# A change to a kernel

A Trainium2 kernel in Tile for eight cores. Each change is traced through the code before it is run; then its result is given, and at the end why.

## The inputs

From the reference program:

~~~python
kernel_name = 'mk_flamingo_gated_d1_seqx_r4_421739'
~~~

The reference program's inputs, by name, type and shape, before any split over the cores:

~~~text
x: bfloat16 [2, 1024, 256]
ctx_1024: bfloat16 [2, 77, 256]
fside_BxS2_0: bfloat16 [2, 77]
g_xattn: bfloat16 [1]
g_ffn: bfloat16 [1]
L0_xattn_Wq: bfloat16 [256, 1024]
L0_xattn_Wk: bfloat16 [256, 1024]
L0_xattn_Wv: bfloat16 [256, 1024]
L0_xattn_Wo: bfloat16 [1024, 256]
L0_ffn_wr: bfloat16 [256, 8]
L0_ffn_br: bfloat16 [8]
L0_ffn_w1: bfloat16 [8, 256, 1024]
L0_ffn_b1: bfloat16 [8, 1024]
L0_ffn_w2: bfloat16 [8, 1024, 256]
L0_ffn_b2: bfloat16 [8, 256]
~~~

## The kernel

This version passes the check below.

~~~python
from contextlib import ExitStack
import concourse.bass as bass
from concourse import mybir
from concourse.libnrt import CoreAddress, get_dma_mask_from_physical
from concourse.masks import make_identity
from concourse.replica_groups import logical_to_physical_core_id
F32 = mybir.dt.float32
BF = mybir.dt.bfloat16
I32 = mybir.dt.int32
F16 = mybir.dt.float16
U32 = mybir.dt.uint32
ALU = mybir.AluOpType
ACT = mybir.ActivationFunctionType
AX = mybir.AxisListType
EPS = 1e-5
def input_shard_spec():
    return {
        "x": ("core_a", ("core_b", "hbm"), None),
        "ctx_1024": ("core_a", None, None),
        "fside_BxS2_0": ("core_a", None),
        "L0_xattn_Wv": (None, ("core_b", "hbm")),
    }
def kernel(tc, ins, outs):
    nc = tc.nc
    x = ins["x"][0]
    ctx = ins["ctx_1024"][0]
    S = 77
    with tc.sbuf_pool(name="sb", bufs=1) as sb, tc.psum_pool(name="ps", bufs=8) as ps, tc.manual_schedule():
        uid = [0]
        def T(shape, dt, name):
            return sb.tile(shape, dt, name=name)
        zz = T([128, 256], BF, "zz")
        def PB(dt=F32, warm=0):
            uid[0] += 1
            p = ps.tile([128, 512 if dt == F32 else 1024], dt, name=f"ps{uid[0]}", tag="ps")
            o = p[:].bitcast(F32) if dt == BF else p[:]
            for _ in range(warm):
                nc.tensor.matmul(o[:, 0:256], lhsT=zz[:, 0:128], rhs=zz[:], start=True, stop=True)
            return p
        def fill(n):
            PB(F32, n)
        xb = T([128, 2, 256], BF, "xb")
        cb = T([S, 256], BF, "cb")
        Wq = T([128, 2, 1024], BF, "Wq")
        Wk = T([128, 2, 1024], BF, "Wk")
        Wv = T([128, 2, 256], BF, "Wv")
        Wo = T([128, 8, 256], BF, "Wo")
        W1 = T([128, 8, 2, 1024], BF, "W1")
        W2K = [(0, 6), (6, 7), (7, 8)]
        W2 = [T([128, 8, k1 - k0, 256], BF, f"W2{k0}") for k0, k1 in W2K]
        wr = T([128, 2, 8], BF, "wr")
        br = T([128, 8], F32, "br")
        row = T([1, 96], BF, "row")
        b1 = T([8, 1024], BF, "b1")
        b2 = T([8, 256], BF, "b2")
        wkv = ins["L0_xattn_Wk"].rearrange("(k p) f -> p k f", p=128)
        wqv = ins["L0_xattn_Wq"].rearrange("(k p) f -> p k f", p=128)
        nc.sync.dma_start(out=xb[:], in_=x.rearrange("(t p) f -> p t f", p=128))
        nc.scalar.dma_start(out=Wk[:, :, 0:512], in_=wkv[:, :, 0:512])
        nc.sync.dma_start(out=cb[:], in_=ctx)
        nc.scalar.dma_start(out=Wq[:, :, 0:512], in_=wqv[:, :, 0:512])
        nc.sync.dma_start(out=Wk[:, :, 512:1024], in_=wkv[:, :, 512:1024])
        nc.sync.dma_start(out=Wq[:, :, 512:1024], in_=wqv[:, :, 512:1024])
        nc.scalar.preload_act_table(ACT.Exp)
        nc.sync.dma_start(out=row[:, 16:16 + S], in_=ins["fside_BxS2_0"][:, :])
        nc.sync.dma_start(out=Wv[:], in_=ins["L0_xattn_Wv"].rearrange("(k p) f -> p k f", p=128))
        nc.sync.dma_start(out=Wo[:], in_=ins["L0_xattn_Wo"].rearrange("(j p) f -> p j f", p=128))
        small = [
            [(wr[:], ins["L0_ffn_wr"].rearrange("(p k) e -> p k e", k=2))],
            [(row[:, 0:1], ins["g_xattn"][None, :]), (row[:, 1:2], ins["g_ffn"][None, :])],
            [(row[:, 2:10], ins["L0_ffn_br"][None, :])],
            [(b1[:], ins["L0_ffn_b1"][:, :])],
            [(b2[:], ins["L0_ffn_b2"][:, :])],
        ]
        def load_w1(e, hold=None, k0=0, k1=2):
            if hold:
                hold(out=W1[0:1, e, k0, 0:2], in_=zz[0:1, 0:2])
            nc.sync.dma_start(out=W1[:, e, k0:k1], in_=ins["L0_ffn_w1"][e].rearrange("(k p) f -> p k f", p=128)[:, k0:k1])
            for dst, src in small[e] if k1 == 2 and e < len(small) else []:
                nc.sync.dma_start(out=dst, in_=src)
        w2v = ins["L0_ffn_w2"].rearrange("e (k p) h -> p e k h", p=128)
        def load_w2():
            for e in range(8):
                nc.sync.dma_start(out=W2[0][:, e], in_=w2v[:, e, 0:6])
            for k, e0, e1 in ((6, 0, 4), (7, 0, 4), (6, 4, 8), (7, 4, 6), (7, 6, 8)):
                nc.sync.dma_start(out=W2[k - 5][:, e0:e1, 0], in_=w2v[:, e0:e1, k])
        pieces = [(i, h) for i in range(2) for h in range(2)]
        every = [T([64, 7, 256], BF, f"every{i}{h}") for i, h in pieces]
        nc.vector.memset(zz[:], 0.0)
        ident = T([128, 128], BF, "ident")
        make_identity(nc, ident[:])
        mhalf = T([128, 2], F32, "mhalf")
        nc.vector.memset(mhalf[:], -0.5)
        nmx = [T([128, 128], BF, f"nmx{i}") for i in range(2)]
        for t in nmx:
            nc.vector.memset(t[:], 0.0)
        vm = T([S, 4, 65], BF, "vm")
        nc.vector.memset(vm[:, :, 64:65], 1.0)
        vall = T([S, 4, 4, 65], BF, "vall")
        ones = T([128, 128], BF, "ones")
        nc.vector.memset(ones[:], 1.0)
        selb = T([128, 8 * S], BF, "selb")
        nc.vector.memset(selb[:], 0.0)
        sel = selb[:].rearrange("p (h s) -> p h s", s=S)
        nc.gpsimd.memset(every[0][:].bitcast(F32), 0.0)
        nc.gpsimd.memset(every[1][:].bitcast(F32), 0.0)
        nc.gpsimd.memset(every[3][:, 4:7].bitcast(F32), 0.0)
        nc.vector.memset(every[2][:], 0.0)
        nc.vector.memset(every[3][:, 0:4], 0.0)
        mv1 = [T([128, 2], F32, f"mv1{i}") for i in range(2)]
        st1 = [T([128, 6], F32, f"st1{i}") for i in range(2)]
        rs1 = [T([128, 1], F32, f"rs1{i}") for i in range(2)]
        ve1 = [T([128, 1], F32, f"ve1{i}") for i in range(2)]
        for i in range(2):
            nc.vector.bn_stats(out=st1[i][:], in_=xb[:, i])
            nc.vector.bn_aggr(out=mv1[i][:], in_=st1[i][:])
            nc.vector.tensor_scalar(out=ve1[i][:], in0=mv1[i][:, 1:2], scalar1=EPS, scalar2=None, op0=ALU.add)
            nc.gpsimd.tensor_tensor(out=rs1[i][:], in0=ve1[i][:], in1=mhalf[:, 0:1], op=ALU.pow)
            if i == 0:
                stack = ExitStack()
                cc = stack.enter_context(tc.collective(replica_groups=[list(range(8))], shared_outs=[vall[:]] + [t[:] for t in every], sems=5))
        for s in range(2):
            v = sel[64 * s:64 * s + 64]
            nc.gpsimd.affine_select(out=v, in_=v, pattern=[[-1, 8], [0, S]], compare_op=ALU.not_equal, fill=1.0, base=0, channel_multiplier=1)
        triU = T([128, 128], BF, "triU")
        iota = T([128, 8, 64], F16, "iota")
        iota8 = T([128, 8], F32, "iota8")
        base = T([128, 2, 8], BF, "base")
        iotaO = T([128, 64], F16, "iotaO")
        thr = T([128, 3, 8], F32, "thr")
        sid = T([128, 5], F32, "sid")
        identh = T([128, 128], F16, "identh")
        identf = T([128, 128], F32, "identf")
        wrf = T([128, 2, 8], F32, "wrf")
        def later():
            nc.gpsimd.memset(triU[:], 1.0)
            nc.gpsimd.affine_select(out=triU[:], in_=triU[:], pattern=[[1, 128]], compare_op=ALU.is_gt, fill=0.0, base=0, channel_multiplier=-1)
            nc.gpsimd.iota(iota[:], [[256, 8], [1, 64]], base=0, channel_multiplier=0, allow_small_or_imprecise_dtypes=True)
            nc.gpsimd.iota(iota8[:], [[1, 8]], base=0, channel_multiplier=0, allow_small_or_imprecise_dtypes=True)
            nc.gpsimd.iota(base[:], [[0, 2], [2, 8]], base=0, channel_multiplier=0, allow_small_or_imprecise_dtypes=True)
            nc.gpsimd.iota(iotaO[:], [[1, 64]], base=64, channel_multiplier=0, allow_small_or_imprecise_dtypes=True)
            nc.gpsimd.iota(thr[:], [[64, 3], [0, 8]], base=64, channel_multiplier=0, allow_small_or_imprecise_dtypes=True)
            nc.gpsimd.iota(sid[:, 0:4], [[512, 4]], base=0, channel_multiplier=1, allow_small_or_imprecise_dtypes=True)
            nc.gpsimd.iota(sid[:, 4:5], [[0, 1]], base=64, channel_multiplier=1, allow_small_or_imprecise_dtypes=True)
            nc.gpsimd.tensor_scalar(out=sid[64:128, 0:4], in0=sid[64:128, 0:4], scalar1=192.0, scalar2=None, op0=ALU.add)
            nc.gpsimd.tensor_scalar(out=sid[64:128, 4:5], in0=sid[64:128, 4:5], scalar1=-64.0, scalar2=None, op0=ALU.add)
            nc.gpsimd.tensor_copy(out=identh[:], in_=ident[:])
            nc.gpsimd.tensor_copy(out=identf[:], in_=ident[:])
            nc.gpsimd.tensor_copy(out=wrf[:], in_=wr[:])
        xn = [T([128, 256], BF, f"xn{i}") for i in range(2)]
        xnT = [T([128, 2, 128], BF, f"xnT{i}") for i in range(2)]
        cT = T([128, 2, S], BF, "cT")
        qT = {(i, a): T([128, 4, 128], BF, f"qT{i}{a}") for i in range(2) for a in range(2)}
        kT = [T([128, 4, S], BF, f"kT{b}") for b in range(2)]
        indf = T([S, 1], F32, "indf")
        tg = T([128, 2], F32, "tg")
        pc = PB(BF, 14)
        for k in range(2):
            nc.tensor.transpose(pc[:, k * 80:k * 80 + S], cb[:, k * 128:(k + 1) * 128], ident[0:S, 0:S])
        nc.scalar.copy(out=cT[:], in_=pc[:, 0:160].rearrange("p (k s) -> p k s", k=2)[:, :, 0:S])
        def ln1(i):
            nc.vector.tensor_scalar(out=xn[i][:], in0=xb[:, i], scalar1=mv1[i][:, 0:1], scalar2=rs1[i][:], op0=ALU.subtract, op1=ALU.mult)
            px = PB(BF)
            for k in range(2):
                nc.tensor.transpose(px[:, k * 128:k * 128 + 128], xn[i][:, k * 128:(k + 1) * 128], ident[:])
            nc.vector.tensor_copy(out=xnT[i][:], in_=px[:, 0:256].rearrange("p (k t) -> p k t", k=2))
        def kproj(b):
            p = PB()
            for j in range(4):
                for k in range(2):
                    nc.tensor.matmul(p[:, j * S:j * S + S], lhsT=Wk[:, k, (4 * b + j) * 128:(4 * b + j + 1) * 128], rhs=cT[:, k, :], start=(k == 0), stop=(k == 1))
            nc.scalar.copy(out=kT[b][:].rearrange("p j s -> p (j s)"), in_=p[:, 0:4 * S])
        def qproj(i, a):
            p = PB()
            for j in range(4):
                for k in range(2):
                    nc.tensor.matmul(p[:, j * 128:j * 128 + 128], lhsT=Wq[:, k, (4 * a + j) * 128:(4 * a + j + 1) * 128], rhs=xnT[i][:, k, :], start=(k == 0), stop=(k == 1))
            nc.scalar.copy(out=qT[i, a][:].rearrange("p j t -> p (j t)"), in_=p[:])
        def vproj():
            pi = PB()
            nc.tensor.matmul(pi[0:S, 0:1], lhsT=row[:, 16:16 + S], rhs=ones[0:1, 0:1], start=True, stop=True)
            p = PB()
            for k in range(2):
                nc.tensor.matmul(p[0:S, 0:256], lhsT=cT[:, k, :], rhs=Wv[:, k, :], start=(k == 0), stop=(k == 1))
            nc.scalar.copy(out=indf[:], in_=pi[0:S, 0:1])
            nc.scalar.activation(vm[:, :, 0:64], p[0:S, 0:256].rearrange("p (h d) -> p h d", d=64), ACT.Copy, scale=indf[:])
            for arm in tc.SwitchCoreId([mybir.EngineType.Pool], n=128):
                q = arm.logical % 4
                total = 0
                for r in range(4):
                    peer = logical_to_physical_core_id(arm.logical - q + r)
                    to = CoreAddress.from_physical(peer)
                    cc.remote_dma(vall[:, q], vm[:], remote_sem=cc.sems[4], pid=to.pnc, routing_id=to.rid, dma_engine_mask=get_dma_mask_from_physical(arm.pa.phys, peer))
                    total += bin(get_dma_mask_from_physical(peer, arm.pa.phys)).count("1")
                cc.wait_inc(cc.sems[4], total, acquire=[vall[:]])
            later()
        def q_of(i, a, jj, s):
            return qT[i, a][64 * s:64 * s + 64, jj, :]
        def k_of(a, jj, s):
            return kT[a][64 * s:64 * s + 64, jj, :]
        nmT = [T([128, 128], BF, f"nmT{i}") for i in range(2)]
        def rowmax(i, a, w=0):
            p = [PB(), PB(F32, w)]
            for jj in range(4):
                for s in range(2):
                    nc.tensor.matmul(p[s][:, jj * S:jj * S + S], lhsT=q_of(i, a, jj, s), rhs=k_of(a, jj, s), start=True, stop=True)
            for s in range(2):
                nc.vector.tensor_reduce(out=nmx[i][:, 64 * s + 4 * a:64 * s + 4 * a + 4], in_=p[s][:, 0:4 * S].rearrange("p (j s) -> p j s", s=S), axis=AX.X, op=ALU.max, negate=True)
        def nmt(i, w=0):
            pt = PB(BF, w)
            nc.tensor.transpose(pt[:, 0:128], nmx[i][:], ident[:])
            nc.scalar.copy(out=nmT[i][:], in_=pt[:, 0:128])
        pT = {(i, a, s): T([S, 4, 128], BF, f"pT{i}{a}{s}") for i in range(2) for a in range(2) for s in range(2)}
        psc = {}
        def score(i, a, w=0):
            psc[i, a] = p = [PB(), PB(F32, w)]
            for jj in range(4):
                for s in range(2):
                    nc.tensor.matmul(p[s][0:S, jj * 128:jj * 128 + 128], lhsT=k_of(a, jj, s), rhs=q_of(i, a, jj, s), start=(jj == 0), stop=False)
        def expo(i, a):
            p = psc[i, a]
            for jj in range(4):
                for s in range(2):
                    r = slice(64 * s, 64 * s + 64)
                    nc.tensor.matmul(p[s][0:S, jj * 128:jj * 128 + 128], lhsT=sel[r, 4 * a + jj, :], rhs=nmT[i][r, :], start=False, stop=(jj == 3))
            for s in range(2):
                nc.scalar.activation(pT[i, a, s][:].rearrange("p j t -> p (j t)"), p[s][0:S], ACT.Exp, scale=0.125)
        cx = {(i, a): T([128, 4, 2, 64], BF, f"cx{i}{a}") for i in range(2) for a in range(2)}
        rc = {(i, a, s): T([128, 4], F32, f"rc{i}{a}{s}") for i in range(2) for a in range(2) for s in range(2)}
        cxT = {(i, a): [T([128, 4, 128], BF, f"cxT{i}{a}")] for i in range(2) for a in range(2)}
        cxT[1, 1] = [T([128, 2, 128], BF, f"cxT11{m}") for m in range(2)]
        x2 = [T([128, 256], F32, f"x2{i}") for i in range(2)]
        def pv(i, a):
            p = [PB(), PB()]
            for s in range(2):
                for jj in range(4):
                    nc.tensor.matmul(p[s][:, jj * 65:jj * 65 + 65], lhsT=pT[i, a, s][:, jj, :], rhs=vall[:, 2 * a + jj // 2, 2 * (jj % 2) + s, :], start=True, stop=True)
            v = [p[s][:, 0:260].rearrange("p (h d) -> p h d", d=65) for s in range(2)]
            for s in range(2):
                nc.vector.reciprocal(out=rc[i, a, s][:], in_=v[s][:, :, 64])
            for s in range(2):
                nc.vector.tensor_tensor(out=cx[i, a][:, :, s, :], in0=v[s][:, :, 0:64], in1=rc[i, a, s][:, :, None].to_broadcast([128, 4, 64]), op=ALU.mult)
        def cxt(i, a):
            n = len(cxT[i, a])
            for m, t in enumerate(cxT[i, a]):
                pt = PB(BF)
                for j in range(4 // n):
                    nc.tensor.transpose(pt[:, j * 128:(j + 1) * 128], cx[i, a][:, 4 // n * m + j].rearrange("p s d -> p (s d)"), ident[:])
                copy = nc.vector.tensor_copy if m or i + a == 0 else nc.scalar.copy
                copy(out=t[:].rearrange("p j t -> p (j t)"), in_=pt[:, 0:512 // n])
        def pair(shape, dt, name):
            return [T(shape, dt, f"{name}{i}") for i in range(2)]
        mv, st, rs, ve = T([128, 2, 2], F32, "mv"), pair([128, 6], F32, "st"), T([128, 2], F32, "rs"), T([128, 2], F32, "ve")
        nm, nmr = T([128, 2], F32, "nm"), T([128, 2], F32, "nmr")
        ctr, sc, m8 = pair([128, 8], F32, "ctr"), pair([128, 8], F32, "sc"), pair([128, 8], F32, "m8")
        i8, oh, jk, code = pair([128, 8], U32, "i8"), pair([128, 8], BF, "oh"), pair([128, 8], F32, "jk"), pair([128, 1], F32, "code")
        xn2, P = pair([128, 256], BF, "xn2_"), [pair([128, 256], BF, f"P{i}h") for i in range(2)]
        x2T = pair([128, 2, 128], F32, "x2T")
        ncs = T([128, 8], F32, "ncs")
        pw, pu, pc2 = {}, {}, {}
        ohT = T([8, 256], BF, "ohT")
        def wo(i, a):
            if a == 0:
                pw[i] = PB()
            for j in range(4):
                nc.tensor.matmul(pw[i][:, 0:256], lhsT=cxT[i, a][j * len(cxT[i, a]) // 4][:, j % (4 // len(cxT[i, a]))], rhs=Wo[:, 4 * a + j, :], start=(a == 0 and j == 0), stop=(a == 1 and j == 3))
        def wo_out(i):
            nc.vector.scalar_tensor_tensor(out=x2[i][:], in0=pw[i][:, 0:256], scalar=tg[:, 0:1], in1=xb[:, i], op0=ALU.mult, op1=ALU.add)
        def ln2(i, step):
            if step == 0:
                nc.vector.bn_stats(out=st[i][:], in_=x2[i][:])
            else:
                nc.vector.bn_aggr(out=mv[:, i], in_=st[i][:])
        def route_t(i):
            pt = PB()
            for k in range(2):
                nc.tensor.transpose(pt[:, k * 128:(k + 1) * 128], x2[i][:].rearrange("t (p k) -> t k p", k=2)[:, k], identf[:])
            nc.scalar.copy(out=x2T[i][:].rearrange("p k t -> p (k t)"), in_=pt[:, 0:256])
        def route_u(i):
            pu[i] = u = PB()
            for k in range(2):
                nc.tensor.matmul(u[:, 0:8], lhsT=x2T[i][:, k], rhs=wrf[:, k, :], start=(k == 0), stop=(k == 1))
        def xnorm(i):
            nc.gpsimd.tensor_scalar(out=xn2[i][:], in0=x2[i][:], scalar1=rs[:, i:i + 1], scalar2=nmr[:, i:i + 1], op0=ALU.mult, op1=ALU.add)
        def pick(i, step):
            if step == 0:
                nc.vector.scalar_tensor_tensor(out=ctr[i][:], in0=ncs[:], scalar=mv[:, i, 0:1], in1=pu[i][:, 0:8], op0=ALU.mult, op1=ALU.add)
            elif step == 1:
                nc.vector.scalar_tensor_tensor(out=sc[i][:], in0=ctr[i][:], scalar=rs[:, i:i + 1], in1=br[:], op0=ALU.mult, op1=ALU.add)
            elif step == 2:
                nc.vector.max(out=m8[i][:], in_=sc[i][:])
            elif step == 3:
                nc.vector.max_index(out=i8[i][:], in_max=m8[i][:], in_values=sc[i][:])
            else:
                nc.vector.tensor_scalar(out=oh[i][:], in0=iota8[:], scalar1=i8[i][:, 0:1], scalar2=None, op0=ALU.is_equal)
        def route_c(i):
            pc2[i] = c = PB()
            nc.tensor.matmul(c[:, 0:8], lhsT=ones[:], rhs=base[:, 0], start=True, stop=False)
            if i:
                nc.tensor.matmul(c[:, 0:8], lhsT=ones[:], rhs=oh[0][:], start=False, stop=False)
            nc.tensor.matmul(c[:, 0:8], lhsT=triU[:], rhs=oh[i][:], start=False, stop=True)
        def slot(i, step):
            if step == 0:
                nc.vector.scalar_tensor_tensor(out=jk[i][:], in0=pc2[i][:, 0:8], scalar=1.0, in1=oh[i][:], op0=ALU.mult, op1=ALU.mult, accum_out=code[i][:])
            else:
                for h in range(2):
                    nc.vector.tensor_scalar(out=P[i][h][:], in0=iota[:, 4 * h:4 * h + 4].rearrange("p e c -> p (e c)"), scalar1=code[i][:], scalar2=None, op0=ALU.is_equal)
        codeh = T([128, 2], F16, "codeh")
        codeB = T([128, 256], F16, "codeB")
        PT = [T([128, 256], BF, f"PT{g}") for g in range(4)]
        pcb = []
        def code_t(step):
            if step:
                nc.scalar.copy(out=codeB[:], in_=pcb[0][:, 0:256])
                return
            p = PB()
            pcb.append(p)
            for i in range(2):
                nc.tensor.matmul(p[:, i * 128:(i + 1) * 128], lhsT=codeh[:, i:i + 1].to_broadcast([128, 128]), rhs=identh[:], start=(i == 0), stop=(i == 1))
        po = {}
        def oh_t():
            p = PB(BF)
            for i in range(2):
                nc.tensor.transpose(p[0:8, i * 128:(i + 1) * 128], oh[i][:], ident[:])
            nc.scalar.copy(out=ohT[:], in_=p[0:8, 0:256])
        def slot_t(g):
            nc.vector.tensor_scalar(out=PT[g][:], in0=codeB[:], scalar1=sid[:, g:g + 1], scalar2=None, op0=ALU.is_equal)
        def residual(i):
            po[i] = PB()
            nc.tensor.matmul(po[i][:, 0:256], lhsT=ohT[:, i * 128:(i + 1) * 128], rhs=b2[:], start=True, stop=False)
        fill(2)
        ln1(0)
        fill(1)
        kproj(0)
        qproj(0, 0)
        ln1(1)
        load_w1(0)
        kproj(1)
        load_w1(1, None, 0, 1)
        qproj(0, 1)
        rowmax(0, 0)
        load_w1(1, nc.vector.tensor_copy, 1, 2)
        vproj()
        load_w1(2)
        for e in range(3, 8):
            load_w1(e)
        load_w2()
        qproj(1, 0)
        rowmax(0, 1)
        qproj(1, 1)
        rowmax(1, 0)
        score(0, 0)
        nmt(0)
        rowmax(1, 1)
        expo(0, 0)
        score(0, 1)
        nmt(1)
        expo(0, 1)
        pv(0, 0)
        score(1, 0)
        expo(1, 0)
        pv(0, 1)
        score(1, 1)
        expo(1, 1)
        cxt(0, 0)
        pv(1, 0)
        cxt(0, 1)
        wo(0, 0)
        pv(1, 1)
        pcs = PB()
        for k in range(2):
            nc.tensor.matmul(pcs[:, 0:8], lhsT=ones[:], rhs=wr[:, k, :], start=(k == 0), stop=False)
        nc.tensor.matmul(pcs[:, 8:16], lhsT=ones[0:1, :], rhs=row[:, 2:10], start=False, stop=True)
        pt = PB()
        nc.tensor.matmul(pt[:, 0:2], lhsT=ones[0:1, :], rhs=row[:, 0:2], start=True, stop=True)
        nc.scalar.activation(tg[:], pt[:, 0:2], ACT.Tanh)
        cxt(1, 0)
        wo(0, 1)
        wo_out(0)
        cxt(1, 1)
        nc.vector.tensor_scalar(out=ncs[:], in0=pcs[:, 0:8], scalar1=-1.0, scalar2=None, op0=ALU.mult)
        nc.vector.tensor_copy(out=br[:], in_=pcs[:, 8:16])
        wo(1, 0)
        wo(1, 1)
        route_t(0)
        b1T = T([128, 8, 8], F32, "b1T")
        pb = PB(BF)
        for f in range(8):
            nc.tensor.transpose(pb[:, 8 * f:8 * f + 8], b1[:, f * 128:(f + 1) * 128], ident[0:8, 0:8])
        ln2(0, 0)
        wo_out(1)
        ln2(0, 1)
        ln2(1, 0)
        ln2(1, 1)
        nc.vector.tensor_scalar(out=ve[:], in0=mv[:, :, 1], scalar1=EPS, scalar2=None, op0=ALU.add)
        nc.gpsimd.tensor_scalar(out=nm[:], in0=mv[:, :, 0], scalar1=-1.0, scalar2=None, op0=ALU.mult)
        nc.gpsimd.tensor_tensor(out=rs[:], in0=ve[:], in1=mhalf[:], op=ALU.pow)
        nc.gpsimd.tensor_tensor(out=nmr[:], in0=nm[:], in1=rs[:], op=ALU.mult)
        xnorm(0)
        xnorm(1)
        route_t(1)
        nc.scalar.copy(out=b1T[:].rearrange("p f e -> p (f e)"), in_=pb[:, 0:64])
        nc.scalar.preload_act_table(ACT.Gelu)
        route_u(0)
        route_u(1)
        pick(0, 0)
        pick(1, 0)
        pick(0, 1)
        pick(1, 1)
        fill(8)
        pick(0, 2)
        pick(1, 2)
        pick(0, 3)
        pick(1, 3)
        pick(0, 4)
        pick(1, 4)
        route_c(0)
        route_c(1)
        pn = PB()
        for i in range(2):
            nc.tensor.matmul(pn[:, 0:8], lhsT=ones[:], rhs=oh[i][:], start=(i == 0), stop=(i == 1))
        oh_t()
        fill(2)
        slot(0, 0)
        slot(1, 0)
        for i in range(2):
            nc.scalar.copy(out=codeh[:, i:i + 1], in_=code[i][:])
        slot(0, 1)
        slot(1, 1)
        pg = [[PB() for h in range(2)] for k in range(2)]
        def gather(i):
            for h in range(2):
                for k in range(2):
                    nc.tensor.matmul(pg[k][h][:, 0:256], lhsT=xn2[i][:, k * 128:(k + 1) * 128], rhs=P[i][h][:], start=(i == 0), stop=(i == 1))
        gather(0)
        v24 = T([128, 3, 8], F32, "v24")
        cm = T([128, 8], F32, "cm")
        ce = T([128, 8], U32, "ce")
        more = T([128, 1], I32, "more")
        nc.vector.tensor_tensor(out=v24[:], in0=pn[:, None, 0:8].to_broadcast([128, 3, 8]), in1=thr[:], op=ALU.subtract)
        nc.vector.max(out=cm[:], in_=v24[:].rearrange("p j e -> p (j e)"))
        nc.vector.max_index(out=ce[:], in_max=cm[:], in_values=v24[:].rearrange("p j e -> p (j e)"))
        nc.vector.tensor_scalar(out=more[:], in0=cm[:, 1:2], scalar1=0.0, scalar2=None, op0=ALU.is_gt)
        xsT = [[T([128, 256], BF, f"xsT{k}{h}") for h in range(2)] for k in range(2)]
        gather(1)
        code_t(0)
        for i in range(2):
            residual(i)
        for h in range(2):
            nc.scalar.copy(out=xsT[0][h][:], in_=pg[0][h][:, 0:256])
            nc.vector.tensor_copy(out=xsT[1][h][:], in_=pg[1][h][:, 0:256])
        class Block:
            def __init__(self, n, bank=None):
                self.n, self.bank = n, bank
                self.ef, self.oe = T([128, 1], F32, f"ef{n}"), T([128, 8], F32, f"oe{n}")
                self.c, self.P = pair([128, 1], F32, f"c{n}_"), pair([128, 64], BF, f"P{n}_")
                self.s = T([128, 1], F32, f"s{n}")
                self.b = [T([128, 8, 8 >> m], F32, f"b{n}{m}") for m in range(4)]
                self.xs = T([128, 2, 64], BF, f"xs{n}")
                self.PT = T([128, 256], BF, f"PT{n}_")
                self.h, self.hp = T([128, 8, 64], BF, f"h{n}"), T([128, 8, 64], F32, f"hp{n}")
                self.W1 = T([128, 2, 1024], BF, f"W1{n}")
                self.W2 = [T([128, k1 - k0, 256], BF, f"W2{n}{k0}") for k0, k1 in W2K]
                self.y = T([128, 256], BF, f"y{n}")
            def find(self, eng):
                eng.tensor_copy(out=self.ef[:], in_=ce[:, self.n:self.n + 1])
                self.e = ce
                sh = self.ef
                if self.n:
                    j, e, sh = (T([128, 1], F32, f"{v}{self.n}") for v in ("j", "e", "sh"))
                    g = T([128, 1], F32, f"g{self.n}")
                    self.e = T([128, 8], U32, f"eu{self.n}")
                    eng.tensor_scalar(out=g[:], in0=self.ef[:], scalar1=8.0, scalar2=None, op0=ALU.is_ge)
                    eng.tensor_scalar(out=j[:], in0=self.ef[:], scalar1=16.0, scalar2=g[:], op0=ALU.is_ge, op1=ALU.add)
                    eng.tensor_scalar(out=g[:], in0=j[:], scalar1=-8.0, scalar2=self.ef[:], op0=ALU.mult, op1=ALU.add)
                    eng.tensor_copy(out=self.ef[:], in_=g[:])
                    eng.tensor_copy(out=self.e[:, self.n:self.n + 1], in_=g[:])
                    eng.tensor_scalar(out=sh[:], in0=j[:], scalar1=0.25, scalar2=g[:], op0=ALU.mult, op1=ALU.add)
                for i in range(2):
                    eng.tensor_scalar(out=self.c[i][:], in0=sh[:], scalar1=-256.0, scalar2=code[i][:], op0=ALU.mult, op1=ALU.add)
                    eng.tensor_scalar(out=self.P[i][:], in0=iotaO[:], scalar1=self.c[i][:], scalar2=None, op0=ALU.is_equal)
                eng.tensor_scalar(out=self.s[:], in0=sh[:], scalar1=256.0, scalar2=sid[:, 4:5], op0=ALU.mult, op1=ALU.add)
                eng.tensor_scalar(out=self.oe[:], in0=iota8[:], scalar1=self.ef[:], scalar2=None, op0=ALU.is_equal)
                eng.tensor_tensor(out=self.b[0][:], in0=b1T[:], in1=self.oe[:, None, :].to_broadcast([128, 8, 8]), op=ALU.mult)
                for n in range(3):
                    m = 4 >> n
                    eng.tensor_tensor(out=self.b[n + 1][:], in0=self.b[n][:, :, 0:m], in1=self.b[n][:, :, m:2 * m], op=ALU.add)
            def psum(self):
                return self.bank or PB()
            def gather(self):
                p = self.psum()
                for k in range(2):
                    for i in range(2):
                        nc.tensor.matmul(p[:, 64 * k:64 * k + 64], lhsT=xn2[i][:, k * 128:(k + 1) * 128], rhs=self.P[i][:], start=(k == 0 and i == 0), stop=(k == 1 and i == 1))
                nc.scalar.copy(out=self.xs[:].rearrange("p k c -> p (k c)"), in_=p[:, 0:128])
            def copy_w1(self):
                self.ev = nc.vector.value_load(self.e[0:1, self.n:self.n + 1], min_val=0, max_val=7)
                nc.vector.tensor_copy(out=self.W1[:], in_=W1[:, bass.ds(self.ev, 1)].rearrange("p o k f -> p (o k) f"))
            def copy_w2(self, n):
                nc.vector.tensor_copy(out=self.W2[n][:], in_=W2[n][:, bass.ds(self.ev, 1)].rearrange("p o k h -> p (o k) h"))
            def w1(self):
                p = self.psum()
                for f in range(8):
                    for k in range(2):
                        nc.tensor.matmul(p[:, 64 * f:64 * f + 64], lhsT=self.W1[:, k, f * 128:(f + 1) * 128], rhs=self.xs[:, k], start=(f == 0 and k == 0), stop=(f == 7 and k == 1))
                nc.vector.tensor_tensor(out=self.hp[:], in0=p[:].rearrange("p (e c) -> p e c", e=8), in1=self.b[3][:].to_broadcast([128, 8, 64]), op=ALU.add)
                nc.scalar.activation(self.h[:], self.hp[:], ACT.Gelu)
            def w2(self, n, direct=False):
                if n == 0:
                    self.py = self.psum()
                k0, k1 = W2K[n]
                for k in range(k0, k1):
                    s = (k + 1) % 2
                    rhs = W2[n][:, bass.ds(self.pe, 1), 0, :].rearrange("p o h -> p (o h)") if direct else self.W2[n][:, k - k0]
                    nc.tensor.matmul(self.py[64 * s:64 * s + 64, 0:256], lhsT=self.h[:, k], rhs=rhs, start=(k < 2), stop=(k > 5))
                if k1 == 8:
                    nc.scalar.copy(out=self.y[:], in_=self.py[:, 0:256])
            def slot_t(self):
                nc.vector.tensor_scalar(out=self.PT[:], in0=codeB[:], scalar1=self.s[:], scalar2=None, op0=ALU.is_equal)
            def back(self, last=False, tiles=(0, 1)):
                back(self.PT, self.y, last, tiles)
        blk = Block(0)
        blk.find(nc.gpsimd)
        blk.copy_w1()
        hT = [T([128, 512], BF, f"hT{f}") for f in range(8)]
        hp = [T([128, 512], F32, f"hp{f}") for f in range(4)] * 2
        for f in range(8):
            p = PB()
            for e in range(8):
                for k in range(2):
                    nc.tensor.matmul(p[:, 64 * e:64 * e + 64], lhsT=W1[:, e, k, f * 128:(f + 1) * 128], rhs=xsT[k][e // 4][:, 64 * (e % 4):64 * (e % 4) + 64], start=(e == 0 and k == 0), stop=(e == 7 and k == 1))
            if f == 4:
                blk.gather()
            nc.vector.tensor_tensor(out=hp[f][:].rearrange("p (e c) -> p e c", e=8), in0=p[:].rearrange("p (e c) -> p e c", e=8), in1=b1T[:, f, :, None].to_broadcast([128, 8, 64]), op=ALU.add)
            nc.scalar.activation(hT[f][:], hp[f][:], ACT.Gelu)
            if f == 0:
                code_t(1)
        blk.w1()
        blk.pe = nc.tensor.value_load(blk.e[0:1, 0:1], min_val=0, max_val=7)
        blk.copy_w2(0)
        for n in range(4):
            slot_t(n)
        blk.slot_t()
        yb = [T([128, 256], BF, f"yb{g}") for g in range(4)]
        py = [PB() for g in range(4)]
        def w2(k, g):
            for s in range(2):
                nc.tensor.matmul(py[g][64 * s:64 * s + 64, 0:256], lhsT=hT[k][:, g * 128 + 64 * s:g * 128 + 64 * s + 64], rhs=W2[max(0, k - 5)][:, 2 * g + s, k if k < 6 else 0], start=(k == 0), stop=(k == 7))
        fo = [T([128, 256], BF, f"fo{i}") for i in range(2)]
        def back(pt, y, last=False, tiles=(0, 1)):
            for i in tiles:
                for s in range(2):
                    nc.tensor.matmul(po[i][64 * s:64 * s + 64, 0:256], lhsT=pt[:, 128 * i + 64 * s:128 * i + 64 * s + 64], rhs=y[:], start=False, stop=last)
        def slots(g, tiles=(0, 1)):
            back(PT[g], yb[g], False, tiles)
        for g in range(4):
            for k in range(6):
                w2(k, g)
        blk.w2(0)
        with tc.If(nc.values_load(more[0:1, 0:1], engines=[mybir.EngineType.PE, mybir.EngineType.DVE, mybir.EngineType.Activation]) > 0, preferred_fallthrough_block=False):
            bank = PB()
            for n in (1, 2):
                rare = Block(n, bank)
                rare.find(nc.vector)
                rare.gather()
                rare.copy_w1()
                rare.w1()
                for half in range(3):
                    rare.copy_w2(half)
                    rare.w2(half)
                rare.slot_t()
                rare.back()
        def yout(g):
            if g == 3:
                nc.vector.tensor_copy(out=yb[g][:], in_=py[g][:, 0:256])
            else:
                nc.scalar.copy(out=yb[g][:], in_=py[g][:, 0:256])
        blk.copy_w2(1)
        for g in range(2):
            for k in range(6, 8):
                w2(k, g)
            yout(g)
        w2(6, 2)
        w2(6, 3)
        blk.w2(1)
        w2(7, 2)
        yout(2)
        slots(0)
        w2(7, 3)
        yout(3)
        slots(1, [0])
        blk.w2(2, True)
        slots(1, [1])
        slots(2)
        for i in range(2):
            slots(3, [i])
            blk.back(True, [i])
            nc.vector.scalar_tensor_tensor(out=fo[i][:], in0=po[i][:, 0:256], scalar=tg[:, 1:2], in1=x2[i][:], op0=ALU.mult, op1=ALU.add)
        rows = outs[0][:, :, :].flatten_outer_dims()
        ov = rows.rearrange("(r t p) f -> p r t f", p=128, t=2)
        oh4 = rows.rearrange("(r t h p) f -> h p r t f", p=64, t=2, h=2)
        for arm in tc.SwitchCoreId([mybir.EngineType.Pool], n=128):
            rank = arm.logical % 8
            first = logical_to_physical_core_id(arm.logical - rank)
            if rank:
                to = CoreAddress.from_physical(first)
                mask = get_dma_mask_from_physical(arm.pa.phys, first)
                for n, (i, h) in enumerate(pieces):
                    cc.remote_dma(every[n][:, rank - 1], fo[i][64 * h:64 * h + 64, :], remote_sem=cc.sems[n], pid=to.pnc, routing_id=to.rid, dma_engine_mask=mask)
            else:
                total = sum(bin(get_dma_mask_from_physical(logical_to_physical_core_id(arm.logical + r), arm.pa.phys)).count("1") for r in range(1, 8))
                for n in range(4):
                    cc.wait_inc(cc.sems[n], total, acquire=[every[n][:]])
        stack.close()
        for i in range(2):
            nc.scalar.dma_start(out=ov[:, 0, i], in_=fo[i][:])
        for n, (i, h) in enumerate(pieces):
            nc.sync.dma_start(out=oh4[h, :, 1:8, i], in_=every[n][:])
~~~

## The check

Each version is built for the chip and then run in the instruction-level simulator with its race detector on. The run must end, and the outputs must be finite and agree with the reference within bounds. A version can fail by a data race, a semaphore race, a deadlock, NaN or inf, wrong values, a read of memory that it has not written, or a refusal by the build. The simulator fills memory that was never written with NaN and refuses most reads of bytes that still belong to an earlier tile. Tile gives a tile its slot at its first write; tiles of one tag take their slots in the order in which the code first writes them, while other ready work may be reordered; a deadlock over slots is found when the kernel is built.

## Change 1, to the kernel above

~~~diff
--- before.py
+++ after.py
@@ -440,7 +440,7 @@
         nc.vector.tensor_tensor(out=v24[:], in0=pn[:, None, 0:8].to_broadcast([128, 3, 8]), in1=thr[:], op=ALU.subtract)
         nc.vector.max(out=cm[:], in_=v24[:].rearrange("p j e -> p (j e)"))
         nc.vector.max_index(out=ce[:], in_max=cm[:], in_values=v24[:].rearrange("p j e -> p (j e)"))
-        nc.vector.tensor_scalar(out=more[:], in0=cm[:, 1:2], scalar1=0.0, scalar2=None, op0=ALU.is_gt)
+        nc.vector.tensor_scalar(out=more[:], in0=cm[:, 0:1], scalar1=0.0, scalar2=None, op0=ALU.is_gt)
         xsT = [[T([128, 256], BF, f"xsT{k}{h}") for h in range(2)] for k in range(2)]
         gather(1)
         code_t(0)
@@ -519,7 +519,7 @@
                 nc.vector.tensor_scalar(out=self.PT[:], in0=codeB[:], scalar1=self.s[:], scalar2=None, op0=ALU.is_equal)
             def back(self, last=False, tiles=(0, 1)):
                 back(self.PT, self.y, last, tiles)
-        blk = Block(0)
+        blk = Block(1)
         blk.find(nc.gpsimd)
         blk.copy_w1()
         hT = [T([128, 512], BF, f"hT{f}") for f in range(8)]
@@ -559,7 +559,7 @@
         blk.w2(0)
         with tc.If(nc.values_load(more[0:1, 0:1], engines=[mybir.EngineType.PE, mybir.EngineType.DVE, mybir.EngineType.Activation]) > 0, preferred_fallthrough_block=False):
             bank = PB()
-            for n in (1, 2):
+            for n in (0, 2):
                 rare = Block(n, bank)
                 rare.find(nc.vector)
                 rare.gather()
~~~

### Trace

1. The diff, hunk by hunk.
 - Hunk 1: `more` is computed from `cm[:, 0:1]` instead of `cm[:, 1:2]`. It touches `cm` (F32, [128, 8]) and `more` (I32, [128, 1]).
 - Hunk 2: the block that always runs becomes `Block(1)`. It touches tiles named with suffix 1, and `find` on the Pool engine now takes its `if self.n:` arm.
 - Hunk 3: the conditional blocks become 0 and 2. Block 0 uses `bank` and `nc.vector`.

2. Hunk 1: does the new operand hold written bytes? `nc.vector.max(out=cm[:], ...)` writes all eight columns in descending order, so column 0 is the largest overflow. `more` is now 1 whenever any expert has more than 64 tokens. Block 0 moved under that condition, so it runs exactly when the largest overflow is positive. That closes on `scalar1=0.0 ... op0=ALU.is_gt`.

3. Does running block 1 always, even with no second overflow, add anything false? If the second value is at most 0, no token has a code in that slot range. Then `self.P[i]`, an `is_equal` of `iotaO` with the shifted code, is zero, and so is the matching part of `self.PT` against `codeB`. The block would add zeros to `po`. The split of blocks (1 always; 0 and 2 if needed) therefore covers the same three overflow blocks. Closed by `op0=ALU.is_equal` in `find` and `slot_t`.

4. Names and space. The set of instances is {0, 1, 2}, as before, so `ef{n}`, `W1{n}`, `W2{n}{k0}` and the rest give the same names and sizes. The extra `j`, `e`, `sh`, `g` and `eu` tiles still exist for 1 and 2 only. No growth; no sum is needed.

5. Is `find` for n = 1 legal on the Pool engine? Its operands, among them `ce`, `ef`, `g`, `j`, `sh`, `code`, `iotaO`, `sid`, `b1T`, `oe`, are all in SBUF. The Trainium skill's PSUM page bars this engine from PSUM, and none of these lies there. The added `is_ge`, `add` and `mult` operations take F32 tiles with [128, 1] scalars, the same form as the existing `scalar2=code[i][:]`. Each core's own partitions are read and written, so no cross-core read arises. Nothing printed refuses it.

6. What does `find` write into `self.e` when n = 1? First `self.e = ce`, then `self.e = T([128, 8], U32, f"eu{self.n}")`, a new tile `eu1`. Its only write is `eng.tensor_copy(out=self.e[:, self.n:self.n + 1], in_=g[:])`, which fills column 1. Columns 0 and 2 to 7 of `eu1` have no writer anywhere.

7. Readers of `blk.e`.
 - `copy_w1`: `nc.vector.value_load(self.e[0:1, self.n:self.n + 1], ...)` reads `eu1[0, 1]`, the column written. `copy_w2` reuses `self.ev`. These close.
 - After `blk.w1()`: `blk.pe = nc.tensor.value_load(blk.e[0:1, 0:1], min_val=0, max_val=7)`. This line is unchanged and has the literal column 0. With `Block(0)`, `blk.e` was `ce`, whose column 0 `max_index` wrote. Now it is `eu1[0, 0]`, four bytes at partition 0 that nobody has written. Is there a memset or full-width copy into `eu1`? `find` shows none, and the tile has its own name with `bufs=1`, so no other tile supplies these bytes.

8. What follows from that load? It is not under the `If`, so it runs on every core and every input. The value is the NaN fill or leftover bytes read as U32. Read as an integer, a NaN pattern is far above `max_val=7`. The value then feeds `W2[n][:, bass.ds(self.pe, 1), 0, :]` in `blk.w2(2, True)`, where axis 1 has size 8, so the index would also be out of bounds. The read of unwritten memory comes first.

9. Hunk 3, remaining. Rare block 0 takes `self.e = ce`, and `copy_w1` loads `ce[0:1, 0:1]`, written by `max_index`. `rare.w2(half)` uses `direct=False`, so it never needs `pe`. `bank` is shared by the two rare blocks in sequence, as n = 1 and 2 used it. `rare.back()` adds into `po` with `start=False` after `residual` opened the group. Nothing new here.

10. Weighing. The overflow arithmetic of the swap is consistent, and no space, engine or order fault was found. The certain fault is the tensor engine's load of `eu1[0, 0]`, a column `find` leaves unwritten for n = 1. It lies on the unconditional path and precedes any effect on the output. Wrong values would follow only if the garbage were accepted as an index. The forecast is a read of memory never written, with an out-of-bounds index behind it.

Verdict before the run: it reads memory that it has not written, or goes out of bounds (chance of passing: 3 in 100).

### Result

The version read memory that it had not written, or went out of bounds.

~~~text
concourse.bass_interp.WorkerFailure: Worker process crashed during simulation: 1 (exit code 1), 2 (exit code 1), 3 (exit code 1), 4 (exit code 1), 5 (exit code 1), 6 (exit code 1), 7 (exit code 1), 8 (exit code 1)
Worker 1 raised RuntimeError: Attempt to read data for sbuf tensor eu1_1440 (id: 162) accessed memory that's uninitialized
(The other workers' errors are in this exception's `raised`, and on stderr.)
~~~

## Why change 1 failed

Another version passed the same check. Against the failing version:

~~~diff
--- before.py
+++ after.py
@@ -514,7 +514,7 @@
                     rhs = W2[n][:, bass.ds(self.pe, 1), 0, :].rearrange("p o h -> p (o h)") if direct else self.W2[n][:, k - k0]
                     nc.tensor.matmul(self.py[64 * s:64 * s + 64, 0:256], lhsT=self.h[:, k], rhs=rhs, start=(k < 2), stop=(k > 5))
                 if k1 == 8:
-                    nc.scalar.copy(out=self.y[:], in_=self.py[:, 0:256])
+                    nc.vector.tensor_copy(out=self.y[:], in_=self.py[:, 0:256])
             def slot_t(self):
                 nc.vector.tensor_scalar(out=self.PT[:], in0=codeB[:], scalar1=self.s[:], scalar2=None, op0=ALU.is_equal)
             def back(self, last=False, tiles=(0, 1)):
@@ -536,7 +536,7 @@
             if f == 0:
                 code_t(1)
         blk.w1()
-        blk.pe = nc.tensor.value_load(blk.e[0:1, 0:1], min_val=0, max_val=7)
+        blk.pe = nc.tensor.value_load(blk.e[0:1, blk.n:blk.n + 1], min_val=0, max_val=7)
         blk.copy_w2(0)
         for n in range(4):
             slot_t(n)
@@ -571,10 +571,7 @@
                 rare.slot_t()
                 rare.back()
         def yout(g):
-            if g == 3:
-                nc.vector.tensor_copy(out=yb[g][:], in_=py[g][:, 0:256])
-            else:
-                nc.scalar.copy(out=yb[g][:], in_=py[g][:, 0:256])
+            nc.scalar.copy(out=yb[g][:], in_=py[g][:, 0:256])
         blk.copy_w2(1)
         for g in range(2):
             for k in range(6, 8):
@@ -588,9 +585,8 @@
         slots(0)
         w2(7, 3)
         yout(3)
-        slots(1, [0])
         blk.w2(2, True)
-        slots(1, [1])
+        slots(1)
         slots(2)
         for i in range(2):
             slots(3, [i])
~~~

The message names `eu1`, the tile `self.e = T([128, 8], U32, f"eu{self.n}")` that `find` creates when `n` is 1. Its only write is `eng.tensor_copy(out=self.e[:, self.n:self.n + 1], in_=g[:])`, which fills column 1.

`blk = Block(1)` makes `blk.e` this tile. `copy_w1` loads column `self.n`, which is written. The unchanged line `blk.pe = nc.tensor.value_load(blk.e[0:1, 0:1], min_val=0, max_val=7)` reads column 0, which no line writes. It stands outside the `If`, so every core executes it, and all eight workers failed; the printed text is worker 1's. The message names only the tile, but the kernel reads `eu1` in just two places: `copy_w1`, whose column 1 is written, and this load. The read reported is therefore this one.

In the passing kernel the same line was safe because `Block(0)` sets `self.e = ce`, whose columns `max_index` writes.

Hunk 2 of the repair loads `blk.e[0:1, blk.n:blk.n + 1]`, the expert number itself. That cures the fault: `blk.w2(2, True)` then picks the right slice of `W2`. The other three hunks move copies between engines and join two calls of `slots`; none of them reads or writes `eu1`.

A chip could be harmed too (not run): whatever bytes stand there would index an axis of eight experts, which can give the wrong weights or an address outside `W2`. The deciding rule, no read of unwritten bytes, comes from the check and the message.

The trace in hindsight. The forecast was right. Step 6 decided it by finding one written column in `eu1`, and step 7 by finding the literal column 0 in the tensor engine's load. Recounted: `find` writes column 1 only, so columns 0 and 2 to 7 stay unwritten, and the load lies outside the `If`. Step 8 put the read of unwritten memory ahead of the index bound; the message, which reports the uninitialized read, bears that out. Step 5 rested partly on "Nothing printed refuses it"; the run reached simulation, so the build took those Pool operands.

To carry over. When a block object is built with another index, look for every read outside its class that hard-codes the old index, such as column 0 of `blk.e`, and check that the new object's tile has that column written.
